# Windowed attention, two mixture-of-experts layers and Newton whitening on image tokens

A Trainium2 kernel in raw Bass, and a series of changes to it. Each change is traced through the code, then its result is given.

The kernel carries 4096 tokens of 128 features through windowed attention, a first expert layer, a whitening by covariance whose inverse root comes from Newton steps, and a second expert layer. `in_order` sorts named steps by step number and then by `ORDER` into `LAYER0`, `MIDDLE` and `LAYER1`, and each compute engine walks these lists and does its own part of each step. Matmul results go through eight PSUM banks: `bank_fills` numbers the named steps' fills of every bank, PE claims a bank with `pe_claim` and signals `bank_full`, and the reader signals `bank_free`. Further semaphores such as `y_sb`, `newton` and `newton_ps` order the SBUF buffers and the Newton chain. `warm` issues extra matmuls on constants, whose results nobody needs.

## The inputs

The reference program's inputs, by name, type and shape:

~~~text
x: float32 [4, 32, 32, 128]
L0_conv_qkv_w: float32 [384, 128]
L0_conv_qkv_b: float32 [384]
L0_conv_proj_w: float32 [128, 128]
L0_conv_proj_b: float32 [128]
L0_ffn_router_w: float32 [128, 8]
L0_ffn_w1: float32 [8, 128, 256]
L0_ffn_w2: float32 [8, 256, 128]
L0_ffn_w3: float32 [8, 128, 256]
L1_conv_gamma: float32 [1, 1, 1, 128]
L1_conv_beta: float32 [1, 1, 1, 128]
L1_ffn_router_w: float32 [128, 8]
L1_ffn_router_b: float32 [8]
L1_ffn_w1: float32 [8, 128, 256]
L1_ffn_b1: float32 [8, 256]
L1_ffn_wg: float32 [8, 256, 256]
L1_ffn_bg: float32 [8, 256]
L1_ffn_wv: float32 [8, 256, 256]
L1_ffn_bv: float32 [8, 256]
L1_ffn_w2: float32 [8, 256, 128]
L1_ffn_b2: float32 [8, 128]
~~~

## The kernel

This version passes the check below. Parts that the changes do not touch are left out, as marked.

~~~python
import numpy as np
import concourse.bass as bass
from concourse import mybir
from contextlib import ExitStack
F32 = mybir.dt.float32
F32R = mybir.dt.float32r
BF16 = mybir.dt.bfloat16
I32, U32, U16 = mybir.dt.int32, mybir.dt.uint32, mybir.dt.uint16
ALU = mybir.AluOpType
ACT = mybir.ActivationFunctionType
AXIS_X = mybir.AxisListType.X
P = 128
TOKENS = 4 * 32 * 32
TILES = TOKENS // P
BLOCK = 512
BLOCKS = TOKENS // BLOCK
BT = BLOCK // P
WIN = 64
BW = BLOCK // WIN
HEADS, HD = 16, 8
HP = HEADS // 2
E, FF = 8, 256
FT = FF // P
UNITS = E * FT
GROUPS, MEMBERS = 4, 32
ATT_EPS, TOK_EPS, WHITEN_EPS = 1e-6, 1e-5, 1e-7
NEWTON_STEPS = 3
# ... lines 28 to 52 left out
def half_constants():
    one = np.uint16(0x3F80)
    return np.concatenate([np.eye(P), np.triu(np.ones((P, P)), 1), np.ones((P, P))], 1).astype(np.uint16) * one
REGION = TOKENS + P
REGION_ROWS = E * REGION + P
PAIRS = 2 * TOKENS
ROW, GATE_AT, PLACE_AT = 130, 128, 129
OUT_OF_RANGE = 1 << 20
FILL = 16
FILLS = -(-REGION_ROWS // (P * FILL))
UNIT = 8
MOE_GROUPS = (8, 16, 16, 31)
GROUP_AT = tuple(sum(MOE_GROUPS[:g]) for g in range(len(MOE_GROUPS)))
GROUP_MAX = max(MOE_GROUPS)
TILES_MOE = sum(MOE_GROUPS)
REGS = 8
RING = 16
YRING = 4
FLIGHTS = 8
CONST_AT, CONST_WIDTH = {}, 0
# ... lines 73 to 75 left out
SMALL_AT, SMALL_WIDTH = {}, 0
for _name, _width in (("qk_bias", 4), ("v_bias", P), ("proj_bias", P), ("router0", E), ("router1", E),
                      ("router1_bias", E), ("gamma", P), ("beta", P), ("b1", UNITS)):
    SMALL_AT[_name] = (SMALL_WIDTH, _width)
    SMALL_WIDTH += _width
PIECES = BLOCKS * BT
BLOCK_STEP = {"a_stats": -7, "a_y": -6, "T": -5, "Q": -4, "K": -3, "Q0": -3, "Kb0": -2, "Q1": -1, "Kb1": -1,
              "V0": 0, "Vm0": 1, "V1": 2, "Vm1": 3, "J": 7, "J_add": 7, "stats1": 7, "rows": 8, "turn": 9}
UNIT_STEP = {"logits": 10, "route": 11, "gates": 11, "place": 12, "list": 13}
PIECE_STEP = {"S": -1, "max": 0, "sub": 0, "exp": 0, "sum": 1, "norm": 1, "PT": 2, "O": 3}
PUT_STEP = 12
SPLIT_STEP = tuple(3 * e - 6 for e in range(E))
TILE0 = PIECES + 1
FOLD_AT, FOLD_GAP = TILE0 + 22, 5
RAW_AT = 31
WARM_PIECE, WARM_BLOCK, WARM_CHAIN = 8, 6, 3
COV_STEP = {"sum0": 0, "c_stats": 0, "yc": 1, "yturn": 2, "mean": 2, "cov": 3}
HEAD1 = {0: 0, 1: 1, 2: 2, 3: 3, 4: 8, 5: 10, 6: 16, 7: 18}
ROUTE1 = (3, 5, 16, 24)
PUT1 = {0: tuple([4] * 8), 1: tuple([6] * 8), 2: tuple(19 + j for j in range(8)), 3: tuple(27 + 2 * j for j in range(8))}
TILE1 = 8
ORDER = ("up", "Vm0", "Vm1", "J", "O", "S", "V0", "V1", "dn", "out", "xt", "ht", "T",
         "a_y", "Kb0", "Kb1", "rows", "route", "white", "max", "J_add", "sub", "sum", "Q", "K", "exp", "Q0", "Q1", "norm",
         "a_stats", "yc", "sum0", "stats1", "turn", "logits", "gates", "place", "list", "put",
         "PT", "split", "fold_w", "fold", "c_stats", "yturn", "mean", "cov")
def tile_steps(layer, at):
    for t in range(TILES_MOE):
        T = layer * TILES_MOE + t
        if t % 2 == 0:
            yield at[t] - 1, "xt", layer * PAIRS_MOE + t // 2
        yield at[t], "up", T
        yield at[t] + 1, "ht", T
        yield at[t] + 2, "dn", T
        yield at[t] + 2, "out", T
def first_layer():
    for n in range(BLOCKS):
        for name, s in BLOCK_STEP.items():
            yield BT * n + s, name, n
    for p in range(PIECES):
        for name, s in PIECE_STEP.items():
            yield p + s, name, p
    for u in range(len(MOE_GROUPS)):
        last = BT * (2 * u + 1)
        for name, s in UNIT_STEP.items():
            yield last + s, name, 2 * u + 1 if name == "logits" else u
        for j in range(UNIT):
            yield last + PUT_STEP + j, "put", u * UNIT + j
    for e in range(E):
        yield SPLIT_STEP[e], "split", e
        yield FOLD_AT + FOLD_GAP * e - 2, "fold_w", e
        yield FOLD_AT + FOLD_GAP * e, "fold", e
    yield from tile_steps(0, [TILE0 + t for t in range(TILES_MOE)])
def between():
    for i in range(BLOCKS):
        for name, s in COV_STEP.items():
            yield i + s, name, i
def second_layer():
    for i in range(BLOCKS):
        b, s, gap = BLOCKS + i, HEAD1[i], 1 if i >= 4 else 0
        yield s, "white", i
        yield s + gap + 0.1, "stats1", b
        yield s + 2 * gap + 0.2, "rows", b
        yield s + 1 + 3 * gap, "turn", b
        if b % 2:
            yield s + 1 + 4 * gap, "logits", b
    for u in range(len(MOE_GROUPS)):
        U, s = len(MOE_GROUPS) + u, ROUTE1[u]
        yield s, "route", U
        yield s, "gates", U
        yield s + (u > 0), "place", U
        yield s + (u > 0), "list", U
        for j in range(UNIT):
            yield PUT1[u][j], "put", U * UNIT + j
    yield from tile_steps(1, [TILE1 + t for t in range(TILES_MOE)])
def in_order(steps):
    return [(name, i) for _, _, i, name in sorted((s, ORDER.index(name), i, name) for s, name, i in steps)]
PAIRS_MOE = (TILES_MOE + 1) // 2
LAYER0, MIDDLE, LAYER1 = in_order(first_layer()), in_order(between()), in_order(second_layer())
PAIR_BANKS, COV_BANKS = (0, 4, 6), (4, 5, 6, 7)
UP_BANKS, WHITE_BANKS = (0, 7), (6, 4)
BANK = {"T": 3, "V0": 3, "V1": 3, "turn": 3, "O": 2, "J": 3, "logits": 2, "place": 2, "xt": 1, "ht": 5, "dn": 4, "fold": 6}
TURNS = {"S": PAIR_BANKS, "PT": PAIR_BANKS, "Q": PAIR_BANKS, "K": PAIR_BANKS, "up": UP_BANKS, "white": WHITE_BANKS,
         "yturn": COV_BANKS, "mean": COV_BANKS, "cov": COV_BANKS}
SIDE, NEWTON0, NEWTON1 = 3, 6, 7
def bank_fills():
    table, needs, filled, turn, pair_end, single_end = {}, {}, [0] * 8, {}, [0] * 8, [0] * 8
    for name, i in LAYER0 + MIDDLE + LAYER1:
        if name in TURNS:
            banks = TURNS[name]
            b = banks[turn.get(banks, 0) % len(banks)]
            turn[banks] = turn.get(banks, 0) + 1
        elif name in BANK:
            b = BANK[name]
        else:
            continue
        needs[name, i] = [(b, filled[b])] if filled[b] else []
        table[name, i] = (b, filled[b])
        filled[b] += 1
        if TURNS.get(name) is PAIR_BANKS:
            pair_end[b + 1] = filled[b]
            if single_end[b + 1]:
                needs[name, i].append((b + 1, single_end[b + 1]))
                single_end[b + 1] = 0
        elif b % 2:
            single_end[b] = filled[b]
            if pair_end[b]:
                needs[name, i].append((b - 1, pair_end[b]))
                pair_end[b] = 0
    return table, needs
FILL_OF, NEEDS = bank_fills()
def build(nc, x, const, halves, small, att_w, proj_w, w13, w2_0, w1gv, w2_1, gv_bias, b2, place, out):
    ctx = ExitStack()
    with ctx:
        def sb(name, shape, dt=F32):
            return ctx.enter_context(nc.sbuf_tensor(name, shape, dt))
        def sem(name):
            return ctx.enter_context(nc.semaphore(name))
        def after(engine, semaphore, count):
            if count > 0:
                engine.wait_ge(semaphore, count)
        X = sb("X", [P, TILES, P])
        C = sb("C", [P, CONST_WIDTH])
        S = sb("S", [P, SMALL_WIDTH])
# ... lines 199 to 219 left out
        RAW = FT * (P + 2 * FF)
# ... lines 221 to 253 left out
        with ExitStack() as attention:
            def asb(name, shape):
                return attention.enter_context(nc.sbuf_tensor(name, shape, F32))
            ya = asb("ya", [P, BT, P])
            yaT = [work[:, k, :] for k in (4, 5)]
            Q = asb("Q", [P, BLOCK])
# ... lines 260 to 264 left out
            PT = asb("PT", [P, HP, P])
            Vm = asb("Vm", [P, BW, 4, HP * HD])
        fetched = sb("fetched", [P, 4, BT, 2 * P])
        rows_b = sb("rows_b", [P, UNIT, 2, ROW])
        yc = sb("yc", [P, 2, BT, P])
        matrices = sb("matrices", [P, 8, P])
        mean_c, cov, covd, sig, N1, tmpn = (matrices[:, k, :] for k in range(6))
        Pm = matrices[:, 6:8, :]
        N2, whiten = covd, cov
        brow = sb("brow", [1, P])
        def features(i):
            return Wh[0][:, i, :].bitcast(F32)
        def sx(p):
            k = p % BT
            return Sx[:, k, :] if k < 3 else spare[:, UNIT * ROW:UNIT * ROW + HEADS * WIN]
        def con(name):
            a, w = CONST_AT[name]
            return C[:, a:a + w]
        def par(name):
            a, w = SMALL_AT[name]
            return S[:, a:a + w]
        ident = con("ident")
        bank = ctx.enter_context(nc.psum_tensor("bank", [P, 8, 512], F32))
# ... lines 288 to 309 left out
        region_set = [sem(f"region_set{l}") for l in range(2)]
        sorted_in = [sem(f"sorted_in{u}") for u in range(2 * len(MOE_GROUPS))]
        row_in = [sem(f"row_in{k}") for k in range(FLIGHTS)]
        y_out = [sem(f"y_out{k}") for k in range(FLIGHTS)]
        xh_sb, sg_sb = sem("xh_sb"), sem("sg_sb")
        fetched_in = [sem(f"fetched_in{k}") for k in range(4)]
        x_sum, stored = sem("x_sum"), sem("stored")
        TRACE_STEP, FIRST_STEP = 10, 13
        region = [nc.dram_tensor(f"region{l}", (REGION_ROWS, ROW), F32).ap() for l in range(2)]
        results = [nc.dram_tensor(f"results{l}", (PAIRS, P), F32).ap() for l in range(2)]
        by_token = [r.rearrange("(p t k) d -> p t (k d)", p=P, k=2) for r in results]
        def xb(i):
            return X[:, i * BT:(i + 1) * BT, :]
        def over_tiles(row):
            return row.unsqueeze(1).to_broadcast([P, BT, P])
        def unit_rows(U):
            if U < len(MOE_GROUPS):
                return (rows_a, rowbuf[:, :, :].rearrange("p (j k) n -> p j k n", k=2), rows_a, rows_c)[U]
            return rows_b if U % 2 else rows_a
        def rows_reused(engine, U):
            last = {2: 0, 4: 2, 6: 4, 7: 5}.get(U)
            if last is not None:
                engine.wait_ge(sorted_in[last], sorted_count(last))
        def sorted_count(U):
            return 16 * (2 * UNIT + (E if U == len(MOE_GROUPS) - 1 else 0))
        block = ctx.enter_context(nc.Block())
        def wait_full(engine, name, i):
            b, k = FILL_OF[name, i]
            engine.wait_ge(bank_full[b], k + 1)
            return b
        def wait_freed(engine, name, i):
            b, k = FILL_OF[name, i]
            engine.wait_ge(bank_free[b], k + 1)
        def free(name, i):
            return bank_free[FILL_OF[name, i][0]]
        def layer_of(T):
            return T // TILES_MOE
        def wait_rows(engine, T):
            k = T % FLIGHTS
            per = [16 * (1 + layer_of(t)) for t in range(k, T + 1, FLIGHTS)]
            engine.wait_ge(row_in[k], sum(per))
        def wait_written(engine, T):
            engine.wait_ge(y_out[T % FLIGHTS], 16 * (T // FLIGHTS + 1))
        def tile_values(engine, T, what, top):
            layer, t = layer_of(T), T % TILES_MOE
            g = max(k for k, at in enumerate(GROUP_AT) if at <= t)
            first = t - GROUP_AT[g]
            _, values = nc.values_load_multi_w_load_instructions(
                todo[0:1, layer * len(MOE_GROUPS) + g, what, first:first + REGS], engines=(engine,), min_val=0,
                max_val=top, skip_runtime_bounds_check_because="the list is clamped where it is made")
            return values
        raw_at = [RAW_AT + FOLD_GAP * e for e in range(E)]
        def sp_tiles(sp, layer):
            for t in range(TILES_MOE):
                T, k = layer * TILES_MOE + t, (layer * TILES_MOE + t) % RING
                if t in GROUP_AT:
                    U = layer * len(MOE_GROUPS) + GROUP_AT.index(t)
# ... lines 367 to 394 left out
        def sp_fetch(sp, layer):
            for i in range(BLOCKS):
                f = layer * BLOCKS + i
                after(sp, x_sum, 2 * (f - 3))
                sp.dma_start(fetched[:, f % 4, :, :], by_token[layer][:, i * BT:(i + 1) * BT, :])\
                    .then_inc(fetched_in[f % 4], 16)
        @block.sync
        def _(sp):
# ... lines 403 to 426 left out
            for i in range(BLOCKS):
                sp.wait_ge(x_sum, 2 * (BLOCKS + i + 1))
                sp.dma_start(out[:, i * BT:(i + 1) * BT, :], xb(i)).then_inc(stored, 16)
            sp.wait_ge(stored, 16 * BLOCKS)
        def pool_power(s, i):
            pool = nc.gpsimd
            pool.wait_ge(var_sb[s], i + 1)
            after(pool, y_sb[s], BT * (i - 1))
            pool.tensor_tensor(rstd[s][:, i % 2, :], var[s][:, i % 2, :], con("minus_half"), ALU.pow).then_inc(rstd_sb[s], 1)
        def pool_step(name, i):
# ... lines 437 to 443 left out
            if name == "T":
                if i == 0:
                    pool.wait_ge(abias_sb, 1)
                pool.wait_ge(y_sb["a"], BT * (i + 1))
                pool.tensor_tensor(xb(i), xb(i), over_tiles(att_bias[:, :]), ALU.add).then_inc(x_bias, 1)
            if name in ("Q0", "Q1"):
                h = int(name[1])
                at = slice(h * BLOCK // 2, (h + 1) * BLOCK // 2)
                wait_freed(pool, "Q", i)
                if i > 0:
                    wait_full(pool, "S", BT * i - 3 + 2 * h)
                pool.tensor_tensor(Q[:, at], tq[:, 0, at], tq[:, 1, at], ALU.add).then_inc(q_m, 1)
            if name == "K":
                wait_freed(pool, "K", i)
                pool.tensor_tensor(kr, tk[:, 0, :], tk[:, 1, :], ALU.add).then_inc(k_r, 1)
            if name == "norm":
                pool.wait_ge(p_rec, i + 1)
                p = sx(i).rearrange("p (h m) -> p h m", h=HEADS)
                pool.tensor_tensor(p, p, srec[:, i % BT, :].unsqueeze(2).to_broadcast([P, HEADS, WIN]), ALU.mult)\
                    .then_inc(p_nrm, 1)
            if name == "stats1":
                pool_power("m", i)
            if name == "c_stats":
                pool_power("c", i)
            if name == "route":
                if i == 0:
                    pool.wait_ge(ld_place, 16)
                rows_reused(pool, i)
                u = i % len(MOE_GROUPS)
# ... lines 473 to 476 left out
            if name == "out":
                T, layer = i, layer_of(i)
                wait_freed(pool, "dn", T)
                if T >= FLIGHTS:
                    wait_written(pool, T - FLIGHTS)
                at = rowbuf[:, T % RING, PLACE_AT:PLACE_AT + 1].bitcast(U32)
                pool.indirect_dma_start(results[layer], bass.IndirectOffsetOnAxis(ap=at, axis=0), ysb[:, T % YRING, :],
                                        None, bounds_check=PAIRS - 1, oob_is_err=False).then_inc(y_out[T % FLIGHTS], 16)
        def pool_put(U, j):
            pool, layer = nc.gpsimd, U // len(MOE_GROUPS)
# ... lines 487 to 529 left out
        def pair_width(q):
            first = 2 * (q % PAIRS_MOE)
            return P * (min(TILES_MOE, first + 2) - first)
        def act_step(name, i):
# ... lines 534 to 547 left out
            if name == "T":
                b = wait_full(act, "T", i)
                act.activation(yaT[i % 2], bank[:, b, :], ACT.Copy).then_inc(free("T", i), 1)
            if name in ("Vm0", "Vm1"):
                v = "V" + name[2]
                b, h = wait_full(act, v, i), BW // 2
                half_w = slice(int(name[2]) * h, int(name[2]) * h + h)
                for j in range(4):
                    act.activation(Vm[:, half_w, j, :].rearrange("p w (q j c) -> p w q j c", q=2, j=4)[:, :, :, j, :],
                                   bank[:, b, 0:h * WIN].rearrange("p (w q j c) -> p w q j c", w=h, q=2, j=4)[:, :, :, j, :],
                                   ACT.Copy).then_inc(free(v, i) if j == 3 else v_sb, 1)
            if name in ("Kb0", "Kb1"):
                h = int(name[2])
# ... lines 561 to 570 left out
            if name == "PT":
                b = wait_full(act, "PT", i)
                act.activation(PT[:, :, :].rearrange("p a n -> p (a n)"),
                               bank[:, b:b + 2, :].rearrange("p b n -> p (b n)"), ACT.Copy).then_inc(free("PT", i), 1)
            if name == "O":
                k, b = i % BT, wait_full(act, "O", i)
                act.activation(On[:, k * P:(k + 1) * P], bank[:, b, 0:P], ACT.Copy).then_inc(free("O", i), 1)
            if name == "rows":
                u, rows = i // 2, unit_rows(i // 2)
                act.wait_ge(nmr_sb["m"], i + 1)
                if i % 2 == 0:
                    rows_reused(act, u)
                at = BT * (i % 2)
                for k in range(BT):
                    act.activation(rows[:, at + k, 0, 0:P], X[:, (i % BLOCKS) * BT + k, :], ACT.Identity,
                                   bias=nmr["m"][:, i % 2, k:k + 1], scale=rstd["m"][:, i % 2, k:k + 1]).then_inc(y_sb["m"], 1)
                act.wait_ge(y_sb["m"], BT * (i + 1))
                act.activation(rows[:, at:at + BT, 1, 0:P], rows[:, at:at + BT, 0, 0:P], ACT.Copy).then_inc(twin_sb, 1)
            if name == "turn":
                b = wait_full(act, "turn", i)
                act.activation(yT[:, i % 2, :], bank[:, b, :], ACT.Copy).then_inc(free("turn", i), 1)
            if name == "gates":
                act.wait_ge(diff_sb, 2 * i + 2)
                act.activation(expo[:, :, :], expo[:, :, :], ACT.Exp).then_inc(exp_sb, 1)
            if name == "xt":
                w, bias = pair_width(i), float(i // PAIRS_MOE)
                b = wait_full(act, "xt", i)
                if bias:
                    act.activation(xh[:, i % 2, 0:w], bank[:, b, 0:w], ACT.Identity, bias=bias).then_inc(xh_sb, 1)
                else:
                    act.activation(xh[:, i % 2, 0:w], bank[:, b, 0:w], ACT.Copy).then_inc(xh_sb, 1)
            if name == "up":
                b = wait_full(act, "up", i)
                if i >= 2:
                    wait_freed(act, "up", i - 2)
                act.activation(sg[:, i % 2, :], bank[:, b, 0:FF], ACT.Silu).then_inc(sg_sb, 1)
            if name == "ht":
# ... lines 608 to 627 left out
        def _(act):
            act.dma_start(qkv_w[:, :, :], att_w).then_inc(ld_att, 16)
            act.dma_start(S[:, :], small).then_inc(ld_small, 16)
            act.dma_start(wo[:, :], proj_w).then_inc(ld_att, 16)
            act.wait_ge(ld_const, 32)
            act.wait_ge(setup, 1)
            for name, i in LAYER0:
                act_step(name, i)
            for name, i in MIDDLE:
                act_step(name, i)
            for name, i in LAYER1:
                act_step(name, i)
        routed = [0]
        def mark(ins):
            ins.then_inc(route, 1)
            routed[0] += 1
            return routed[0]
        def hold(count_):
            nc.vector.wait_ge(route, count_)
        def over_experts(row):
            return row.unsqueeze(2).to_broadcast([P, UNIT, E])
        def pick_first(values, best, first, k):
            v = nc.vector
            hold(mark(v.tensor_reduce(best[:, :], values[:, :, :], AXIS_X, ALU.max)))
            hold(mark(v.tensor_tensor(won[:, :, :], values[:, :, :], over_experts(best[:, :]), ALU.is_equal)))
            hold(mark(v.tensor_tensor(won[:, :, :], won[:, :, :],
                                      con("first_wins").unsqueeze(1).to_broadcast([P, UNIT, E]), ALU.mult)))
            hold(mark(v.tensor_reduce(first[:, :], won[:, :, :], AXIS_X, ALU.max)))
            hold(mark(v.tensor_tensor(chosen[:, :, k, :], won[:, :, :], over_experts(first[:, :]), ALU.is_equal)))
        def dve_norm(s, i, block_, eps_):
            dve, v = nc.vector, nc.vector
            for k in range(BT):
                v.bn_stats(stats[s][:, k, :], X[:, block_ * BT + k, :]).then_inc(st[s], 1)
            for k in range(BT):
                dve.wait_ge(st[s], i * BT + k + 1)
                v.bn_aggr(mv[s][:, i % 2, k, :], stats[s][:, k, :]).then_inc(mv_sb[s], 1)
            dve.wait_ge(mv_sb[s], BT * (i + 1))
            after(dve, rstd_sb[s], i - 1)
            v.tensor_scalar(var[s][:, i % 2, :], mv[s][:, i % 2, :, 1], eps_, None, ALU.add).then_inc(var_sb[s], 1)
        def dve_shift(s, i):
            dve = nc.vector
            dve.wait_ge(rstd_sb[s], i + 1)
            nc.vector.scalar_tensor_tensor(out=nmr[s][:, i % 2, :], in0=mv[s][:, i % 2, :, 0], scalar=-1.0, in1=rstd[s][:, i % 2, :],
                                           op0=ALU.mult, op1=ALU.mult).then_inc(nmr_sb[s], 1)
        def rotate(name, i, dst, col, done):
            b, dve = wait_full(nc.vector, name, i), nc.vector
            for h in range(2):
                table = con("rope")[:, (col + h) * WIN:(col + h + 1) * WIN].unsqueeze(1).to_broadcast([P, BW, WIN])
                nc.vector.scalar_tensor_tensor(
                    out=dst[:, h, :].rearrange("p (w m) -> p w m", w=BW),
                    in0=bank[:, b + h, :].rearrange("p (w m) -> p w m", w=BW),
                    scalar=par("qk_bias")[:, col + h:col + h + 1], in1=table, op0=ALU.add, op1=ALU.mult)\
                    .then_inc(free(name, i) if h else done, 1)
        def dve_step(name, i):
            dve, v = nc.vector, nc.vector
            if name == "fold_w":
                dve_fold(i)
            if name == "fold":
                b = FILL_OF["fold", i][0]
                dve.wait_ge(w1h, i + 1)
                v.tensor_tensor(Wl[1][:, i, :], bank[:, b, :], Wh[1][:, i, :].bitcast(F32), ALU.subtract)\
                    .then_inc(free("fold", i), 1)
            if name == "a_stats":
                if i == 1:
                    dve.wait_ge(ld_x1, 16)
                dve_norm("a", i, i, ATT_EPS)
            if name == "a_y":
                dve_shift("a", i)
                if i == 0:
                    dve.wait_ge(ld_small, 16)
                    dve.wait_ge(abias_ps, 1)
                    v.tensor_tensor(att_bias[:, :], bank[:, SIDE, 0:P], par("proj_bias"), ALU.add).then_inc(abias_sb, 1)
            if name == "Q":
                after(dve, q_m, 2 * i)
                rotate("Q", i, tq, 0, q_t)
            if name == "K":
                after(dve, k_bd, 8 * i)
                rotate("K", i, tk, 2, k_t)
            if name == "max":
                b = wait_full(dve, "S", i)
                v.tensor_reduce(smax[:, i % BT, :], bank[:, b:b + 2, :].rearrange("p b (h m) -> p (b h) m", m=WIN),
                                AXIS_X, ALU.max).then_inc(s_max, 1)
            if name == "sub":
                b = FILL_OF["S", i][0]
                dve.wait_ge(s_max, i + 1)
                if i >= BT:
                    wait_full(dve, "PT", i - BT)
                v.tensor_tensor(sx(i).rearrange("p (h m) -> p h m", h=HEADS),
                                bank[:, b:b + 2, :].rearrange("p b (h m) -> p (b h) m", m=WIN),
                                smax[:, i % BT, :].unsqueeze(2).to_broadcast([P, HEADS, WIN]), ALU.subtract)\
                    .then_inc(free("S", i), 1)
            if name == "sum":
                dve.wait_ge(p_exp, i + 1)
                v.tensor_reduce(ssum[:, i % BT, :], sx(i).rearrange("p (h m) -> p h m", h=HEADS), AXIS_X, ALU.add)\
                    .then_inc(p_sum, 1)
                dve.wait_ge(p_sum, i + 1)
                after(dve, p_nrm, i - BT + 1)
                v.reciprocal(srec[:, i % BT, :], ssum[:, i % BT, :]).then_inc(p_rec, 1)
            if name == "J_add":
                dve.wait_ge(x_bias, i + 1)
                b = wait_full(dve, "J", i)
                v.tensor_tensor(xb(i), xb(i), bank[:, b, :].rearrange("p (t c) -> p t c", t=BT), ALU.add)\
                    .then_inc(free("J", i), 1)
            if name == "white":
                b = wait_full(dve, "white", i)
                v.tensor_tensor(xb(i), xb(i), bank[:, b, :].rearrange("p (t c) -> p t c", t=BT), ALU.add)\
                    .then_inc(free("white", i), 1)
            if name == "stats1":
                wait_freed(dve, "white" if i >= BLOCKS else "J", i % BLOCKS)
                dve_norm("m", i, i % BLOCKS, TOK_EPS)
            if name == "rows":
# ... lines 739 to 745 left out
            if name == "xt":
# ... lines 747 to 749 left out
                if bias:
                    v.scalar_tensor_tensor(out=xl[:, i % 2, 0:w], in0=bank[:, b, 0:w], scalar=float(bias), in1=high,
                                           op0=ALU.add, op1=ALU.subtract).then_inc(free("xt", i), 1)
                else:
                    v.tensor_tensor(xl[:, i % 2, 0:w], bank[:, b, 0:w], high, ALU.subtract).then_inc(free("xt", i), 1)
            if name == "up":
                b = FILL_OF["up", i][0]
                dve.wait_ge(sg_sb, i + 1)
                if i >= 2:
                    wait_full(dve, "ht", i - 2)
                v.scalar_tensor_tensor(out=hh[:, i % 2, :], in0=sg[:, i % 2, :],
                                       scalar=rowbuf[:, i % RING, GATE_AT:GATE_AT + 1], in1=bank[:, b, FF:2 * FF],
# ... lines 762 to 791 left out
        def dve_sum(f):
            dve, i = nc.vector, f % BLOCKS
            dve.wait_ge(fetched_in[f % 4], 16 * (f // 4 + 1))
            for k in range(2):
                if k:
                    dve.wait_ge(x_sum, 2 * f + 1)
                nc.vector.tensor_tensor(xb(i), xb(i), fetched[:, f % 4, :, k * P:(k + 1) * P], ALU.add).then_inc(x_sum, 1)
# ... lines 799 to 899 left out
        def _(dve):
# ... lines 901 to 908 left out
            def link(ins):
                ins.then_inc(newton, 1)
                step[0] += 1
                dve.wait_ge(newton, step[0])
# ... lines 913 to 927 left out
            link(nc.vector.tensor_tensor(cov, cov, tmpn, ALU.add))
            nc.vector.tensor_tensor(covd, cov, ident, ALU.mult).then_inc(centre_d, 1)
            dve.wait_ge(centre_d, 1)
            link(nc.vector.tensor_reduce(diag[:, :], covd, AXIS_X, ALU.add))
            assert step[0] == TRACE_STEP - 1
            dve.wait_ge(newton_ps, 3)
            link(nc.vector.tensor_copy(trace[:, :], bank[:, NEWTON0, 0:1]))
            link(nc.vector.reciprocal(rtrace[:, :], trace[:, :]))
# ... lines 936 to 939 left out
            for it in range(NEWTON_STEPS - 1):
                old, new = Pm[:, it % 2, :], Pm[:, (it + 1) % 2, :]
                link(nc.vector.tensor_scalar(tmpn, old, 1.5, None, ALU.mult))
                dve.wait_ge(newton_ps, 3 * it + 4)
                link(nc.vector.tensor_copy(N1, bank[:, NEWTON0, 0:P]))
                dve.wait_ge(newton_ps, 3 * it + 5)
                link(nc.vector.tensor_copy(N2, bank[:, NEWTON1, 0:P]))
                dve.wait_ge(newton_ps, 3 * it + 6)
                link(nc.vector.scalar_tensor_tensor(out=new, in0=bank[:, NEWTON0, 0:P], scalar=-0.5, in1=tmpn,
                                                    op0=ALU.mult, op1=ALU.add))
            dve.wait_ge(wh_ready, 1)
            nc.vector.scalar_tensor_tensor(out=whiten, in0=Pm[:, (NEWTON_STEPS - 1) % 2, :],
                                           scalar=rstrace[:, 0:1], in1=par("gamma"), op0=ALU.mult, op1=ALU.mult)\
                .then_inc(wh_ready, 1)
            dve.wait_ge(newton_ps, 3 * (NEWTON_STEPS - 1) + 4)
            nc.vector.tensor_tensor(brow[:, :], bank[0:1, NEWTON1, 0:P], par("beta")[0:1, :], ALU.add).then_inc(brow_sb, 1)
            for name, i in LAYER1:
                dve_step(name, i)
            for i in range(BLOCKS):
                dve_sum(BLOCKS + i)
        experts = {}
        def pe_claim(name, i):
            for b, count_ in NEEDS[name, i]:
                nc.tensor.wait_ge(bank_free[b], count_)
            return FILL_OF[name, i][0]
        def warm(b, n):
            for _ in range(n):
                nc.tensor.matmul(bank[:, b, 0:3 * P], before_b, half[:, :].bitcast(BF16), start=True, stop=True)
        def fill_done(name, i):
            return bank_full[FILL_OF[name, i][0]]
        def pe_step(name, i):
# ... lines 971 to 973 left out
            if name == "T":
                b = pe_claim("T", i)
                pe.wait_ge(y_sb["a"], BT * (i + 1))
                for k in range(BT):
                    last = nc.tensor.transpose(bank[:, b, k * P:(k + 1) * P], ya[:, k, :], ident)
# ... lines 979 to 1016 left out
            if name == "O":
                n, k, b = i // BT, i % BT, pe_claim(name, i)
                wait_freed(pe, "PT", i)
                if k % 2 == 0:
                    pe.wait_ge(v_sb, 6 * n + 3 * (k // 2 + 1))
# ... lines 1022 to 1029 left out
                                          PT[r, 4 * q + j, w * WIN:(w + 1) * WIN], start=(j == 0), stop=(j == 3))
                last.then_inc(fill_done(name, i), 1)
            if name == "J":
                b = pe_claim("J", i)
                for k in range(BT):
                    wait_freed(pe, "O", BT * i + k)
                    last = mm(bank[:, b, k * P:(k + 1) * P], On[:, k * P:(k + 1) * P], wo[:, :], start=True, stop=True)
                last.then_inc(fill_done("J", i), 1)
            if name == "white":
                b = pe_claim("white", i)
                if i == 0:
                    pe.wait_ge(brow_sb, 1)
                warm(b, WARM_BLOCK)
                for k in range(BT):
                    o = bank[:, b, k * P:(k + 1) * P]
                    mm(o, features(i)[:, k * P:(k + 1) * P], whiten, start=True, stop=False)
                    last = mm(o, ident[0:1, 0:1].to_broadcast([1, P]), brow[:, :], start=False, stop=True)
                last.then_inc(fill_done("white", i), 1)
            if name == "turn":
                b, rows, at = pe_claim("turn", i), unit_rows(i // 2), BT * (i % 2)
                if i >= BLOCKS:
                    warm(b, WARM_BLOCK)
                pe.wait_ge(y_sb["m"], BT * (i + 1))
                for k in range(BT):
                    last = nc.tensor.transpose(bank[:, b, k * P:(k + 1) * P], rows[:, at + k, 0, 0:P], ident)
                last.then_inc(fill_done("turn", i), 1)
            if name == "logits":
                b = pe_claim("logits", i)
                for j in range(UNIT):
                    if j % BT == 0:
                        wait_freed(pe, "turn", i - 1 + j // BT)
                    last = mm(bank[:, b, j * E:(j + 1) * E], yT[:, j // BT, (j % BT) * P:(j % BT + 1) * P],
                              par(f"router{i // BLOCKS}"), start=True, stop=True)
                last.then_inc(fill_done("logits", i), 1)
            if name == "place":
                b = pe_claim("place", i)
# ... lines 1066 to 1068 left out
                for k in range(1, UNIT + 1):
                    last = mm(bank[:, b, k * E:(UNIT + 1) * E], ones_b, m[:, 0:(UNIT + 1 - k) * E], start=False,
                              stop=(k == UNIT))
                last.then_inc(fill_done("place", i), 1)
            if name == "xt":
                b, first = pe_claim("xt", i), (i // PAIRS_MOE) * TILES_MOE + 2 * (i % PAIRS_MOE)
                for k in range(pair_width(i) // P):
                    wait_rows(pe, first + k)
                    last = nc.tensor.transpose(bank[:, b, k * P:(k + 1) * P], rowbuf[:, (first + k) % RING, 0:P], ident)
                last.then_inc(fill_done("xt", i), 1)
            if name == "up":
                layer, t = layer_of(i), i % TILES_MOE
# ... lines 1081 to 1087 left out
                if i == TILES_MOE:
                    wait_freed(pe, "fold", E - 1)
                b, pair = pe_claim("up", i), layer * PAIRS_MOE + t // 2
                wait_freed(pe, "xt", pair)
                wh, wl = (w[layer][:, bass.ds(experts[i], 1), :].rearrange("p a n -> p (a n)") for w in (Wh, Wl))
                at = slice((t % 2) * P, (t % 2 + 1) * P)
                high, low = xh[:, pair % 2, at], xl[:, pair % 2, at]
                mm(bank[:, b, :], low, wh, start=True, stop=False)
                mm(bank[:, b, :], high, wh, start=False, stop=False)
                mm(bank[:, b, :], high, wl, start=False, stop=True).then_inc(fill_done("up", i), 1)
            if name == "ht":
                b = pe_claim("ht", i)
                wait_freed(pe, "up", i)
                for ft in range(FT):
                    last = nc.tensor.transpose(bank[:, b, ft * P:(ft + 1) * P], hh[:, i % 2, ft * P:(ft + 1) * P], ident)
                last.then_inc(fill_done("ht", i), 1)
            if name == "dn":
                layer, b = layer_of(i), pe_claim("dn", i)
                if i % TILES_MOE == 0:
                    pe.wait_ge(ld_w2[layer], 16)
                wait_freed(pe, "ht", i)
                for ft in range(FT):
                    last = mm(bank[:, b, 0:P], hT[:, i % 2, ft * P:(ft + 1) * P],
                              W2[layer][:, bass.ds(experts[i] * FT + ft, 1), :].rearrange("p a n -> p (a n)"),
                              start=(ft == 0), stop=(ft == FT - 1))
                last.then_inc(fill_done("dn", i), 1)
            if name == "yturn":
                b = pe_claim("yturn", i)
                warm(b, WARM_BLOCK)
                pe.wait_ge(y_sb["c"], BT * (i + 1))
                for k in range(BT):
                    last = nc.tensor.transpose(bank[:, b, k * P:(k + 1) * P], yc[:, i % 2, k, :], ident)
                last.then_inc(fill_done("yturn", i), 1)
            if name == "mean":
                b = pe_claim("mean", i)
                for k in range(BT):
                    last = mm(bank[:, b, 0:P], con("block_mean"), yc[:, i % 2, k, :], start=(k == 0), stop=(k == BT - 1))
                last.then_inc(fill_done("mean", i), 1)
            if name == "cov":
                b = pe_claim("cov", i)
                warm(b, WARM_BLOCK)
                wait_freed(pe, "mean", i)
                for k in range(BT):
                    y = yc[:, i % 2, k, :]
                    last = mm(bank[:, b, 0:P], y, y, start=(k == 0), stop=(k == BT - 1))
                last.then_inc(fill_done("cov", i), 1)
        def pe_fold(e):
            pe, mm = nc.tensor, nc.tensor.matmul
            b = pe_claim("fold", e)
            pe.wait_ge(w1_ready, (FT + 2) * (e + 1))
            pe.wait_ge(share_sb, 2)
            for ht in range(FT):
                mm(bank[:, b, :], raw1[:, ht * P:(ht + 1) * P], raw1[:, FF + ht * 2 * FF:FF + (ht + 1) * 2 * FF],
                   start=(ht == 0), stop=False)
            mm(bank[:, b, :], ident[0:E, e:e + 1].to_broadcast([E, P]), gv_row, start=False, stop=True)\
                .then_inc(fill_done("fold", e), 1)
        @block.tensor
        def _(pe):
            mm = nc.tensor.matmul
            pe.wait_ge(ld_small, 16)
            pe.wait_ge(ld_att, 32)
            mm(bank[:, SIDE, 0:P], par("v_bias"), wo[:, :], start=True, stop=True).then_inc(abias_ps, 1)
            pe.wait_ge(ld_const, 32)
            pe.wait_ge(abias_sb, 1)
# ... lines 1152 to 1155 left out
            for name, i in MIDDLE[-12:]:
                if name in ("yturn", "mean", "cov"):
                    wait_freed(pe, name, i)
            mm(bank[:, NEWTON0, 0:P], con("block_mean"), means[:, :], start=True, stop=True)
            mm(bank[:, NEWTON0, P:P + 1], means[:, :], con("block_mean")[:, 0:1], start=True, stop=True)\
                .then_inc(newton_ps, 1)
            warm(5, WARM_CHAIN)
            pe.wait_ge(newton, 2)
            mm(bank[:, NEWTON1, 0:P], means[0:BLOCKS, :], means[0:BLOCKS, :], start=True, stop=True).then_inc(newton_ps, 1)
            warm(5, 3 * WARM_CHAIN)
            pe.wait_ge(newton, TRACE_STEP - 1)
            mm(bank[:, NEWTON0, 0:1], con("same_group"), diag[:, :], start=True, stop=True).then_inc(newton_ps, 1)
            for it in range(NEWTON_STEPS - 1):
                old = Pm[:, it % 2, :]
                warm(5, 2 * WARM_CHAIN)
                pe.wait_ge(newton, FIRST_STEP + 4 * it)
                mm(bank[:, NEWTON0, 0:P], old, old, start=True, stop=True).then_inc(newton_ps, 1)
                mm(bank[:, NEWTON1, 0:P], old, sig, start=True, stop=True).then_inc(newton_ps, 1)
                warm(5, WARM_CHAIN)
                pe.wait_ge(newton, FIRST_STEP + 4 * it + 3)
                mm(bank[:, NEWTON0, 0:P], N1, N2, start=True, stop=True).then_inc(newton_ps, 1)
            warm(5, 2 * WARM_CHAIN)
            pe.wait_ge(wh_ready, 2)
            mm(bank[0:1, NEWTON1, 0:P], minus_mean[:, 0:1], whiten, start=True, stop=True).then_inc(newton_ps, 1)
            for name, i in LAYER1:
                pe_step(name, i)
def _tokens(x):
    return x.reshape(8, 8, 2, 2, 8, 2, P).transpose(5, 1, 4, 0, 3, 2, 6).reshape(P, TILES, P)
def _image(y):
    return y.reshape(2, 8, 8, 8, 2, 2, P).transpose(3, 1, 5, 4, 2, 0, 6).reshape(4, 32, 32, P)
def _columns(width, at, **arrays):
    table = np.zeros((P, width), np.float32)
    for name, a in arrays.items():
        col, w = at[name]
        table[:a.shape[0], col:col + w] = a
    return table
# ... lines 1192 to 1222 left out
def kernel(**inputs):
    import concourse.bacc as bacc
    from concourse.bass_utils import run_bass_kernel_spmd
    arrays = {k: np.ascontiguousarray(v) for k, v in _layout({k: np.asarray(v) for k, v in inputs.items()}).items()}
    nc = bacc.Bacc("TRN2", target_bir_lowering=False, num_devices=1)
    aps = {k: nc.dram_tensor(f"{k}_dram", v.shape, mybir.dt.from_np(v.dtype), kind="ExternalInput").ap() for k, v in arrays.items()}
    out = nc.dram_tensor("out_dram", (P, TILES, P), F32, kind="ExternalOutput").ap()
    build(nc, out=out, **aps)
    r = run_bass_kernel_spmd(nc, [{f"{k}_dram": v for k, v in arrays.items()}], core_ids=[0])
    return _image(r.results[0]["out_dram"])
~~~

## The check

Each version is built for the chip and then run in the instruction-level simulator with its race detector on. The run must end, and the outputs must be finite and agree with the reference within bounds. A version can fail by a data race (a PSUM bank conflict among them), a semaphore race, a deadlock, NaN or inf, wrong values, a read of memory that it has not written, or a refusal by the build. The simulator fills memory that was never written with NaN and refuses most reads of bytes that still belong to an earlier tile.

## Change 1, to the kernel above

This one passes the check and is taken as given; some later changes start from it.

~~~diff
--- before.py
+++ after.py
@@ -79,8 +79,8 @@
     SMALL_AT[_name] = (SMALL_WIDTH, _width)
     SMALL_WIDTH += _width
 PIECES = BLOCKS * BT
-BLOCK_STEP = {"a_stats": -7, "a_y": -6, "T": -5, "Q": -4, "K": -3, "Q0": -3, "Kb0": -2, "Q1": -1, "Kb1": -1,
-              "V0": 0, "Vm0": 1, "V1": 2, "Vm1": 3, "J": 7, "J_add": 7, "stats1": 7, "rows": 8, "turn": 9}
+BLOCK_STEP = {"a_stats": -8, "a_y": -7, "T": -6, "Q": -5, "Q_turn": -4, "K": -4, "K_turn": -3, "Q0": -3, "Kb0": -2,
+              "Q1": -1, "Kb1": -1, "V0": 0, "Vm0": 1, "V1": 2, "Vm1": 3, "J": 7, "J_add": 7, "stats1": 7, "rows": 8, "turn": 9}
 UNIT_STEP = {"logits": 10, "route": 11, "gates": 11, "place": 12, "list": 13}
 PIECE_STEP = {"S": -1, "max": 0, "sub": 0, "exp": 0, "sum": 1, "norm": 1, "PT": 2, "O": 3}
 PUT_STEP = 12
@@ -94,10 +94,10 @@
 ROUTE1 = (3, 5, 16, 24)
 PUT1 = {0: tuple([4] * 8), 1: tuple([6] * 8), 2: tuple(19 + j for j in range(8)), 3: tuple(27 + 2 * j for j in range(8))}
 TILE1 = 8
-ORDER = ("up", "Vm0", "Vm1", "J", "O", "S", "V0", "V1", "dn", "out", "xt", "ht", "T",
-         "a_y", "Kb0", "Kb1", "rows", "route", "white", "max", "J_add", "sub", "sum", "Q", "K", "exp", "Q0", "Q1", "norm",
-         "a_stats", "yc", "sum0", "stats1", "turn", "logits", "gates", "place", "list", "put",
-         "PT", "split", "fold_w", "fold", "c_stats", "yturn", "mean", "cov")
+ORDER = ("up", "Vm0", "Vm1", "O", "S", "J", "V0", "V1", "dn", "out", "xt", "ht",
+         "a_y", "Kb0", "Kb1", "rows", "route", "white", "max", "sub", "J_add", "stats1", "a_stats", "Q_turn", "K_turn", "sum", "exp",
+         "Q0", "Q1", "norm", "yc", "sum0", "T", "turn", "logits", "gates", "place", "list", "put",
+         "PT", "Q", "K", "split", "fold_w", "fold", "c_stats", "yturn", "mean", "cov")
 def tile_steps(layer, at):
     for t in range(TILES_MOE):
         T = layer * TILES_MOE + t
@@ -151,11 +151,10 @@
     return [(name, i) for _, _, i, name in sorted((s, ORDER.index(name), i, name) for s, name, i in steps)]
 PAIRS_MOE = (TILES_MOE + 1) // 2
 LAYER0, MIDDLE, LAYER1 = in_order(first_layer()), in_order(between()), in_order(second_layer())
-PAIR_BANKS, COV_BANKS = (0, 4, 6), (4, 5, 6, 7)
-UP_BANKS, WHITE_BANKS = (0, 7), (6, 4)
-BANK = {"T": 3, "V0": 3, "V1": 3, "turn": 3, "O": 2, "J": 3, "logits": 2, "place": 2, "xt": 1, "ht": 5, "dn": 4, "fold": 6}
-TURNS = {"S": PAIR_BANKS, "PT": PAIR_BANKS, "Q": PAIR_BANKS, "K": PAIR_BANKS, "up": UP_BANKS, "white": WHITE_BANKS,
-         "yturn": COV_BANKS, "mean": COV_BANKS, "cov": COV_BANKS}
+PAIRED = {"S": (0, 4), "PT": (6,), "Q": (6,), "K": (6,)}
+COV_BANKS, UP_BANKS, WHITE_BANKS = (4, 5, 6, 7), (0, 7), (6, 4)
+BANK = {"T": 2, "V0": 3, "V1": 3, "turn": 3, "O": 2, "J": 3, "logits": 2, "place": 2, "xt": 1, "ht": 5, "dn": 4, "fold": 6}
+TURNS = {**PAIRED, "up": UP_BANKS, "white": WHITE_BANKS, "yturn": COV_BANKS, "mean": COV_BANKS, "cov": COV_BANKS}
 SIDE, NEWTON0, NEWTON1 = 3, 6, 7
 def bank_fills():
     table, needs, filled, turn, pair_end, single_end = {}, {}, [0] * 8, {}, [0] * 8, [0] * 8
@@ -171,7 +170,7 @@
         needs[name, i] = [(b, filled[b])] if filled[b] else []
         table[name, i] = (b, filled[b])
         filled[b] += 1
-        if TURNS.get(name) is PAIR_BANKS:
+        if name in PAIRED:
             pair_end[b + 1] = filled[b]
             if single_end[b + 1]:
                 needs[name, i].append((b + 1, single_end[b + 1]))
@@ -274,6 +273,8 @@
         brow = sb("brow", [1, P])
         def features(i):
             return Wh[0][:, i, :].bitcast(F32)
+        def on(n):
+            return On if n % 2 else spare[:, 0:BLOCK]
         def sx(p):
             k = p % BT
             return Sx[:, k, :] if k < 3 else spare[:, UNIT * ROW:UNIT * ROW + HEADS * WIN]
@@ -453,7 +454,7 @@
                 if i > 0:
                     wait_full(pool, "S", BT * i - 3 + 2 * h)
                 pool.tensor_tensor(Q[:, at], tq[:, 0, at], tq[:, 1, at], ALU.add).then_inc(q_m, 1)
-            if name == "K":
+            if name == "K_turn":
                 wait_freed(pool, "K", i)
                 pool.tensor_tensor(kr, tk[:, 0, :], tk[:, 1, :], ALU.add).then_inc(k_r, 1)
             if name == "norm":
@@ -574,7 +575,7 @@
                                bank[:, b:b + 2, :].rearrange("p b n -> p (b n)"), ACT.Copy).then_inc(free("PT", i), 1)
             if name == "O":
                 k, b = i % BT, wait_full(act, "O", i)
-                act.activation(On[:, k * P:(k + 1) * P], bank[:, b, 0:P], ACT.Copy).then_inc(free("O", i), 1)
+                act.activation(on(i // BT)[:, k * P:(k + 1) * P], bank[:, b, 0:P], ACT.Copy).then_inc(free("O", i), 1)
             if name == "rows":
                 u, rows = i // 2, unit_rows(i // 2)
                 act.wait_ge(nmr_sb["m"], i + 1)
@@ -697,10 +698,10 @@
                     dve.wait_ge(ld_small, 16)
                     dve.wait_ge(abias_ps, 1)
                     v.tensor_tensor(att_bias[:, :], bank[:, SIDE, 0:P], par("proj_bias"), ALU.add).then_inc(abias_sb, 1)
-            if name == "Q":
+            if name == "Q_turn":
                 after(dve, q_m, 2 * i)
                 rotate("Q", i, tq, 0, q_t)
-            if name == "K":
+            if name == "K_turn":
                 after(dve, k_bd, 8 * i)
                 rotate("K", i, tk, 2, k_t)
             if name == "max":
@@ -1033,13 +1034,12 @@
                 b = pe_claim("J", i)
                 for k in range(BT):
                     wait_freed(pe, "O", BT * i + k)
-                    last = mm(bank[:, b, k * P:(k + 1) * P], On[:, k * P:(k + 1) * P], wo[:, :], start=True, stop=True)
+                    last = mm(bank[:, b, k * P:(k + 1) * P], on(i)[:, k * P:(k + 1) * P], wo[:, :], start=True, stop=True)
                 last.then_inc(fill_done("J", i), 1)
             if name == "white":
                 b = pe_claim("white", i)
                 if i == 0:
                     pe.wait_ge(brow_sb, 1)
-                warm(b, WARM_BLOCK)
                 for k in range(BT):
                     o = bank[:, b, k * P:(k + 1) * P]
                     mm(o, features(i)[:, k * P:(k + 1) * P], whiten, start=True, stop=False)
@@ -1047,8 +1047,6 @@
                 last.then_inc(fill_done("white", i), 1)
             if name == "turn":
                 b, rows, at = pe_claim("turn", i), unit_rows(i // 2), BT * (i % 2)
-                if i >= BLOCKS:
-                    warm(b, WARM_BLOCK)
                 pe.wait_ge(y_sb["m"], BT * (i + 1))
                 for k in range(BT):
                     last = nc.tensor.transpose(bank[:, b, k * P:(k + 1) * P], rows[:, at + k, 0, 0:P], ident)
@@ -1113,7 +1111,6 @@
                 last.then_inc(fill_done("dn", i), 1)
             if name == "yturn":
                 b = pe_claim("yturn", i)
-                warm(b, WARM_BLOCK)
                 pe.wait_ge(y_sb["c"], BT * (i + 1))
                 for k in range(BT):
                     last = nc.tensor.transpose(bank[:, b, k * P:(k + 1) * P], yc[:, i % 2, k, :], ident)
~~~

## Change 2, to the kernel above

~~~diff
--- before.py
+++ after.py
@@ -1159,22 +1159,17 @@
             mm(bank[:, NEWTON0, 0:P], con("block_mean"), means[:, :], start=True, stop=True)
             mm(bank[:, NEWTON0, P:P + 1], means[:, :], con("block_mean")[:, 0:1], start=True, stop=True)\
                 .then_inc(newton_ps, 1)
-            warm(5, WARM_CHAIN)
             pe.wait_ge(newton, 2)
             mm(bank[:, NEWTON1, 0:P], means[0:BLOCKS, :], means[0:BLOCKS, :], start=True, stop=True).then_inc(newton_ps, 1)
-            warm(5, 3 * WARM_CHAIN)
             pe.wait_ge(newton, TRACE_STEP - 1)
             mm(bank[:, NEWTON0, 0:1], con("same_group"), diag[:, :], start=True, stop=True).then_inc(newton_ps, 1)
             for it in range(NEWTON_STEPS - 1):
                 old = Pm[:, it % 2, :]
-                warm(5, 2 * WARM_CHAIN)
                 pe.wait_ge(newton, FIRST_STEP + 4 * it)
                 mm(bank[:, NEWTON0, 0:P], old, old, start=True, stop=True).then_inc(newton_ps, 1)
                 mm(bank[:, NEWTON1, 0:P], old, sig, start=True, stop=True).then_inc(newton_ps, 1)
-                warm(5, WARM_CHAIN)
                 pe.wait_ge(newton, FIRST_STEP + 4 * it + 3)
                 mm(bank[:, NEWTON0, 0:P], N1, N2, start=True, stop=True).then_inc(newton_ps, 1)
-            warm(5, 2 * WARM_CHAIN)
             pe.wait_ge(wh_ready, 2)
             mm(bank[0:1, NEWTON1, 0:P], minus_mean[:, 0:1], whiten, start=True, stop=True).then_inc(newton_ps, 1)
             for name, i in LAYER1:
~~~

The change removes the warm matmuls into bank 5 from the tensor engine's Newton chain, leaving its other matmuls and waits as they were. Two things are to be checked: whether the waits on newton and wh_ready alone order every overwrite of NEWTON0 and NEWTON1 after the vector engine's reads, and whether no later reader or semaphore count depends on what warm wrote to bank 5.

`warm` issues matmuls with neither a wait nor a `then_inc`, so it never ordered PE against the vector engine. Counting from `FIRST_STEP` = 13, the four `link` calls of round 0 bring `newton` to 14 for `tmpn`, 15 for the copy of `NEWTON0`, 16 for the copy of `NEWTON1` and 17 for `new`, which reads `NEWTON0`. PE waits for 16 before `N1` and `N2` go into `NEWTON0`, and for 17 before round 1 overwrites both banks. The last write, into `NEWTON1`, waits for `wh_ready` 2, raised after link 21. The earlier waits for 2 and 9 are kept. The overwrites stay behind the reads.

`warm(5, ...)` wrote columns 0:384 of bank 5. In `LAYER1` only "ht" has bank 5: "up" has (0, 7), "white" (6, 4), the others 1 to 4. Its transposes write columns 0:256 themselves before `fill_done`, and all its calls but the first follow one another without a warm into bank 5. `FILL_OF` numbers named steps only, and the kept matmuls still bring `newton_ps` to 10. Nothing rests on the removed writes.

Verdict: it passes the check.

Result: the version passed the check.

## Change 3, on top of change 1

~~~diff
--- before.py
+++ after.py
@@ -80,7 +80,7 @@
     SMALL_WIDTH += _width
 PIECES = BLOCKS * BT
 BLOCK_STEP = {"a_stats": -8, "a_y": -7, "T": -6, "Q": -5, "Q_turn": -4, "K": -4, "K_turn": -3, "Q0": -3, "Kb0": -2,
-              "Q1": -1, "Kb1": -1, "V0": 0, "Vm0": 1, "V1": 2, "Vm1": 3, "J": 7, "J_add": 7, "stats1": 7, "rows": 8, "turn": 9}
+              "Q1": -1, "Kb1": -1, "V0": 0, "Vm0": 1, "V1": 2, "Vm1": 3, "J": 7, "stats1": 7, "rows": 8, "turn": 9}
 UNIT_STEP = {"logits": 10, "route": 11, "gates": 11, "place": 12, "list": 13}
 PIECE_STEP = {"S": -1, "max": 0, "sub": 0, "exp": 0, "sum": 1, "norm": 1, "PT": 2, "O": 3}
 PUT_STEP = 12
@@ -95,7 +95,7 @@
 PUT1 = {0: tuple([4] * 8), 1: tuple([6] * 8), 2: tuple(19 + j for j in range(8)), 3: tuple(27 + 2 * j for j in range(8))}
 TILE1 = 8
 ORDER = ("up", "Vm0", "Vm1", "O", "S", "J", "V0", "V1", "dn", "out", "xt", "ht",
-         "a_y", "Kb0", "Kb1", "rows", "route", "white", "max", "sub", "J_add", "stats1", "a_stats", "Q_turn", "K_turn", "sum", "exp",
+         "a_y", "Kb0", "Kb1", "rows", "route", "white", "max", "sub", "stats1", "a_stats", "Q_turn", "K_turn", "sum", "exp",
          "Q0", "Q1", "norm", "yc", "sum0", "T", "turn", "logits", "gates", "place", "list", "put",
          "PT", "Q", "K", "split", "fold_w", "fold", "c_stats", "yturn", "mean", "cov")
 def tile_steps(layer, at):
@@ -273,8 +273,6 @@
         brow = sb("brow", [1, P])
         def features(i):
             return Wh[0][:, i, :].bitcast(F32)
-        def on(n):
-            return On if n % 2 else spare[:, 0:BLOCK]
         def sx(p):
             k = p % BT
             return Sx[:, k, :] if k < 3 else spare[:, UNIT * ROW:UNIT * ROW + HEADS * WIN]
@@ -575,7 +573,7 @@
                                bank[:, b:b + 2, :].rearrange("p b n -> p (b n)"), ACT.Copy).then_inc(free("PT", i), 1)
             if name == "O":
                 k, b = i % BT, wait_full(act, "O", i)
-                act.activation(on(i // BT)[:, k * P:(k + 1) * P], bank[:, b, 0:P], ACT.Copy).then_inc(free("O", i), 1)
+                act.activation(On[:, k * P:(k + 1) * P], bank[:, b, 0:P], ACT.Copy).then_inc(free("O", i), 1)
             if name == "rows":
                 u, rows = i // 2, unit_rows(i // 2)
                 act.wait_ge(nmr_sb["m"], i + 1)
@@ -724,7 +722,7 @@
                 dve.wait_ge(p_sum, i + 1)
                 after(dve, p_nrm, i - BT + 1)
                 v.reciprocal(srec[:, i % BT, :], ssum[:, i % BT, :]).then_inc(p_rec, 1)
-            if name == "J_add":
+            if name == "J":
                 dve.wait_ge(x_bias, i + 1)
                 b = wait_full(dve, "J", i)
                 v.tensor_tensor(xb(i), xb(i), bank[:, b, :].rearrange("p (t c) -> p t c", t=BT), ALU.add)\
@@ -1034,12 +1032,13 @@
                 b = pe_claim("J", i)
                 for k in range(BT):
                     wait_freed(pe, "O", BT * i + k)
-                    last = mm(bank[:, b, k * P:(k + 1) * P], on(i)[:, k * P:(k + 1) * P], wo[:, :], start=True, stop=True)
+                    last = mm(bank[:, b, k * P:(k + 1) * P], On[:, k * P:(k + 1) * P], wo[:, :], start=True, stop=True)
                 last.then_inc(fill_done("J", i), 1)
             if name == "white":
                 b = pe_claim("white", i)
                 if i == 0:
                     pe.wait_ge(brow_sb, 1)
+                warm(b, WARM_BLOCK)
                 for k in range(BT):
                     o = bank[:, b, k * P:(k + 1) * P]
                     mm(o, features(i)[:, k * P:(k + 1) * P], whiten, start=True, stop=False)
@@ -1047,6 +1046,8 @@
                 last.then_inc(fill_done("white", i), 1)
             if name == "turn":
                 b, rows, at = pe_claim("turn", i), unit_rows(i // 2), BT * (i % 2)
+                if i >= BLOCKS:
+                    warm(b, WARM_BLOCK)
                 pe.wait_ge(y_sb["m"], BT * (i + 1))
                 for k in range(BT):
                     last = nc.tensor.transpose(bank[:, b, k * P:(k + 1) * P], rows[:, at + k, 0, 0:P], ident)
@@ -1111,6 +1112,7 @@
                 last.then_inc(fill_done("dn", i), 1)
             if name == "yturn":
                 b = pe_claim("yturn", i)
+                warm(b, WARM_BLOCK)
                 pe.wait_ge(y_sb["c"], BT * (i + 1))
                 for k in range(BT):
                     last = nc.tensor.transpose(bank[:, b, k * P:(k + 1) * P], yc[:, i % 2, k, :], ident)
~~~

The change drops on(n) so that O and J use the single buffer On, runs the vector engine's J_add work under the name J, and restores three warm calls. Two things are to be checked: whether J's matmuls have read each slice of On before the O copy of the next block overwrites it, and whether the vector engine's earlier wait for J's bank can always be met.

`in_order` sorts by step and then by `ORDER`, where "O" precedes "J". J(0) is at step 7, and so is O(4), slice 0 of block 1. Bank 2 is filled by T0, T1, T2, O0, O1, O2, O3, T3, O4, which makes O(0) fill 3 and O(4) fill 8. PE issues O(4) ahead of J(0); once it raises `bank_full[2]` to 9, ACT copies O(4) into `On[:, 0:128]`. J(0) at k = 0 reads those same columns after `wait_freed(pe, "O", 0)`, which asks for `bank_free[2]` at 4. That count covers the copy of O(0) and says nothing of O(4), while the copy of O(4) waits only for its own fill. Copy and matmul race over `On`, and block 0 can be projected from block 1's values.

The vector engine's wait for J(0) stands at step 7 too. Ahead of J(0) on PE, O(4) claims bank 2 behind T(3), and S(8) claims bank 0 behind S(6); both are freed at step 6. Waits for later blocks come after this unordered read.

Verdict: it fails with a data race.

Result: the version failed with a data race.

~~~text
RaceCondition: Single-core race (core 0)
READ(On) without proper synchronization with prior op WRITE(On) which is Activation instruction #81, but this READ is only synchronized with Activation instructions through #80.
Prior Instruction I-3531 : ACT Activation wait:S[bank_full2]>=9 out=[dt.float32@On_set:[[512, 128], [1, 128]]] in=[dt.float32@bank_set+1024:[[4096, 128], [1, 128]], 0, 1, 0] func=ActivationFunctionType.Copy  update:S[bank_free2]++1
Current Instruction I-8526 :  PE Matmult wait:S[bank_free2]>=4 out=[dt.float32@bank_set+1536:[[4096, 128], [1, 128]]] in=[dt.float32@wo_set:[[128, 128], [1, 128]], dt.float32@On_set:[[512, 128], [1, 128]]] start_tensor_calc=True stop_tensor_calc=True tile_size=(128, 128) tile_position=(0, 0) 
~~~

## Change 4, on top of change 1

~~~diff
--- before.py
+++ after.py
@@ -1040,6 +1040,7 @@
                 b = pe_claim("white", i)
                 if i == 0:
                     pe.wait_ge(brow_sb, 1)
+                warm(b, WARM_BLOCK)
                 for k in range(BT):
                     o = bank[:, b, k * P:(k + 1) * P]
                     mm(o, features(i)[:, k * P:(k + 1) * P], whiten, start=True, stop=False)
@@ -1047,6 +1048,8 @@
                 last.then_inc(fill_done("white", i), 1)
             if name == "turn":
                 b, rows, at = pe_claim("turn", i), unit_rows(i // 2), BT * (i % 2)
+                if i >= BLOCKS:
+                    warm(b, WARM_BLOCK)
                 pe.wait_ge(y_sb["m"], BT * (i + 1))
                 for k in range(BT):
                     last = nc.tensor.transpose(bank[:, b, k * P:(k + 1) * P], rows[:, at + k, 0, 0:P], ident)
@@ -1111,6 +1114,7 @@
                 last.then_inc(fill_done("dn", i), 1)
             if name == "yturn":
                 b = pe_claim("yturn", i)
+                warm(b, WARM_BLOCK)
                 pe.wait_ge(y_sb["c"], BT * (i + 1))
                 for k in range(BT):
                     last = nc.tensor.transpose(bank[:, b, k * P:(k + 1) * P], yc[:, i % 2, k, :], ident)
@@ -1122,7 +1126,6 @@
                 last.then_inc(fill_done("mean", i), 1)
             if name == "cov":
                 b = pe_claim("cov", i)
-                warm(b, WARM_BLOCK)
                 wait_freed(pe, "mean", i)
                 for k in range(BT):
                     y = yc[:, i % 2, k, :]
@@ -1156,22 +1159,17 @@
             mm(bank[:, NEWTON0, 0:P], con("block_mean"), means[:, :], start=True, stop=True)
             mm(bank[:, NEWTON0, P:P + 1], means[:, :], con("block_mean")[:, 0:1], start=True, stop=True)\
                 .then_inc(newton_ps, 1)
-            warm(5, WARM_CHAIN)
             pe.wait_ge(newton, 2)
             mm(bank[:, NEWTON1, 0:P], means[0:BLOCKS, :], means[0:BLOCKS, :], start=True, stop=True).then_inc(newton_ps, 1)
-            warm(5, 3 * WARM_CHAIN)
             pe.wait_ge(newton, TRACE_STEP - 1)
             mm(bank[:, NEWTON0, 0:1], con("same_group"), diag[:, :], start=True, stop=True).then_inc(newton_ps, 1)
             for it in range(NEWTON_STEPS - 1):
                 old = Pm[:, it % 2, :]
-                warm(5, 2 * WARM_CHAIN)
                 pe.wait_ge(newton, FIRST_STEP + 4 * it)
                 mm(bank[:, NEWTON0, 0:P], old, old, start=True, stop=True).then_inc(newton_ps, 1)
                 mm(bank[:, NEWTON1, 0:P], old, sig, start=True, stop=True).then_inc(newton_ps, 1)
-                warm(5, WARM_CHAIN)
                 pe.wait_ge(newton, FIRST_STEP + 4 * it + 3)
                 mm(bank[:, NEWTON0, 0:P], N1, N2, start=True, stop=True).then_inc(newton_ps, 1)
-            warm(5, 2 * WARM_CHAIN)
             pe.wait_ge(wh_ready, 2)
             mm(bank[0:1, NEWTON1, 0:P], minus_mean[:, 0:1], whiten, start=True, stop=True).then_inc(newton_ps, 1)
             for name, i in LAYER1:
~~~

The change restores the warm calls in white, turn and yturn and removes those in cov and in the Newton chain. Two things are to be checked: whether every column that a restored warm writes is overwritten by its step before a reader is released, and whether newton and wh_ready alone order the Newton matmuls against the vector engine's reads of NEWTON0 and NEWTON1.

A restored `warm` writes columns 0:384 of a bank that `pe_claim` has just obtained. "turn" and "yturn" follow it with four transposes of 128 columns, and "white" with four pairs of matmuls; each step covers all 512 columns and signals on its last instruction. In "white" the first matmul of each pair has `start=True`, which, by the Trainium skill's page "PSUM — Partial Sum Buffer", clears the bank's written bits and overwrites, so the second adds to that product alone. In "cov", now without warm, k = 0 has `start=True` and needs no prior write. No reader meets warm's values.

The Newton calls of `warm` wrote bank 5 only and carried no wait and no increment. The vector engine's round 0 counts from 13: `N1` copied at 15, `N2` at 16, `new` at 17. PE waits for 16 before it overwrites `NEWTON0` with the product of the copies, and for 17 before round 1 overwrites `NEWTON0` and `NEWTON1`. The closing write to `NEWTON1` waits for `wh_ready` 2, which follows round 1's reads. These waits, with the kept ones for 2, 9, 13 and 20, order the chain by themselves.

Verdict: it passes the check.

Result: the version passed the check.
